# A change to a kernel

A Trainium2 kernel in raw Bass. Each change is traced through the code before it is run; then its result is given, and at the end why.

## The inputs

From the reference program:

~~~python
kernel_name = 'mk_xattn_ffn_d1_seqx_r4_f78b94'
~~~

The reference program's inputs, by name, type and shape:

~~~text
x: float32 [4, 512, 256]
ctx_1024: float32 [4, 1024, 256]
mask_BxS2_ik0: int32 [4, 1024]
L0_xattn_w_q: float32 [256, 256]
L0_xattn_w_k: float32 [256, 256]
L0_xattn_w_v: float32 [256, 256]
L0_xattn_w_o: float32 [256, 256]
L0_ffn_ln1_weight: float32 [256]
L0_ffn_ln1_bias: float32 [256]
L0_ffn_ln2_weight: float32 [256]
L0_ffn_ln2_bias: float32 [256]
L0_ffn_qkv_weight: float32 [384, 256]
L0_ffn_proj_weight: float32 [256, 256]
L0_ffn_router_weight: float32 [8, 256]
L0_ffn_moe_w1: float32 [8, 256, 512]
L0_ffn_moe_w2: float32 [8, 512, 256]
~~~

## The kernel

This version passes the check below. Parts that the changes do not touch are left out, as marked.

~~~python
import numpy as np
import concourse.bass as bass
from concourse import mybir
from contextlib import ExitStack
F32 = mybir.dt.float32
F32R = mybir.dt.float32r
BF16 = mybir.dt.bfloat16
I32 = mybir.dt.int32
ALU = mybir.AluOpType
ACT = mybir.ActivationFunctionType
AX = mybir.AxisListType
P = 128
B, SQ, SK, D = 4, 512, 1024, 256
H, DK = 16, 16
KC = D // P
QT, KT = SQ // P, SK // P
NT = B * QT
EPS = 1e-5
# ... lines 19 to 27 stand in the diff
assert sum(MASK_PARTS) == MASKED * DK ** 0.5
def attention_jobs():
    def proj(b):
        jobs = [("xT", b)] + [("q", b, j) for j in range(QT)] + [("trq", b)]
# ... lines 32 to 71 stand in the diff
    def sb(name, shape, dt):
        return ctx.enter_context(nc.sbuf_tensor(name, shape, dt))
    def sem(name):
        return ctx.enter_context(nc.semaphore(name))
# ... lines 76 to 90 stand in the diff
    std = sb("std", [P, NT], F32)
    rstd = sb("rstd", [P, NT], F32)
    xT_hi = sb("xT_hi", [P, KC, SQ], F32R)
    xT_lo = sb("xT_lo", [P, KC, SQ], F32R)
    craw = sb("craw", [P, KC, 512], F32)
    c_hi = sb("c_hi", [P, KC, SK], F32R)
    c_lo = sb("c_lo", [P, KC, SK], F32R)
    rope_b = sb("rope_b", [P, 2, D], F32)
# ... lines 99 to 143 stand in the diff
        b, r = divmod(tile, QT + KT)
        return index[("trq", b) if r < QT else ("trk", b, (r - QT) // 4)]
    def piece_job(j):
        return 3 * j[1] + (0 if j[0] == "trq" else 1 + j[2])
    def pieces_stored(last, i):
        return sum(t % 2 == i for t in range(last + 1))
# ... lines 150 to 231 stand in the diff
        for i in range(2):
            nc.gpsimd.memset(vaug[i][:, :, :, DK:DK + 1], 1.0).then_inc(values_prepared, 1)
# ... lines 234 to 268 stand in the diff
                return
            act.wait_ge(pe_done, n + 1)
            src = wide[n % 2]
            if kind == "kv":
                b, kt = j[1:]
                if kt == 0:
                    if b < 2:
                        act.wait_ge(values_prepared, 3)
                    else:
                        act.wait_ge(pv_done, 32 * (b - 1))
                nc.scalar.activation(vaug[b % 2][:, kt, :, 0:DK],
                                     src[:, 1, 0:D].rearrange("p (h d) -> p h d", h=H), ACT.Copy).then_inc(act_done, 1)
                return
            if kind in ("xT", "oT"):
                m = last_before(n, ("q", "oP"))
                if m >= 0:
                    act.wait_ge(pe_done, m + 1)
# ... lines 286 to 298 stand in the diff
                act.wait_ge(pe_done, index[("out", quad - 1)] + 1)
# ... lines 300 to 317 stand in the diff
    def _(dve):
        steps = [0]
        def step(ins):
            steps[0] += 1
            ins.then_inc(dve_step, 1)
# ... lines 323 to 366 stand in the diff
            if kind in ("xT", "oT"):
                nc.vector.tensor_tensor(xT_lo[:, :, :], slot[:, :, :], xT_hi[:, :, :].bitcast(F32), ALU.subtract).then_inc(dve_done, 1)
                if kind == "xT" and j[1] + 1 < B:
                    key_tables(j[1] + 1)
                if j == ("xT", 0):
                    normalise(1)
                elif kind == "oT" and j[1] + 2 < B:
                    normalise(j[1] + 2)
            elif kind in ("q", "kv"):
                r = tile_number(j)
                if r >= 2:
                    before_last = [m for m in range(n) if jobs[m][0] in ("q", "kv")][-2]
                    dve.wait_ge(pool_done, pool_count(before_last))
                    if r >= 8:
                        dve.wait_ge(pe_done, transposed_by(r - 8) + 1)
                if kind == "q":
                    c, s = cos[:, j[2], :], sin[:, j[2], :]
                else:
# ... lines 385 to 406 stand in the diff
                if b > 0 and first == 0:
                    dve.wait_ge(pe_done, index[("oT", b - 1)] + 1)
                if j[1] > 0:
                    dve.wait_ge(dve_done, index[("out", j[1] - 1)] + 1)
                o = slot[:, 0, :].rearrange("p (q h e) -> p q h e", q=QT, e=32)
                step(nc.vector.reciprocal(rec[:, :].rearrange("p (q h e) -> p q h e", q=QT, e=1), o[:, :, :, DK:DK + 1]))
                settle()
                nc.vector.tensor_tensor(attn[:, :, first:first + 64].rearrange("p q (h d) -> p q h d", d=DK), o[:, :, :, 0:DK],
                                        rec[:, :].rearrange("p (q h e) -> p q h e", q=QT, e=1).to_broadcast([P, QT, 4, DK]),
                                        ALU.mult).then_inc(dve_done, 1)
            elif kind == "oP":
# ... lines 418 to 430 stand in the diff
        pe.wait_ge(values_prepared, 3)
        def project(out, hi, lo, t, w, cols=slice(0, D)):
            for i, (a, c) in enumerate(((hi, w_hi[w]), (hi, w_lo[w]), (lo, w_hi[w]))):
                for k in range(KC):
                    last = nc.tensor.matmul(out, a[:, k, P * t:P * t + P], c[:, k, cols],
                                            start=(i, k) == (0, 0), stop=(i, k) == (2, KC - 1))
            return last
        def job(j):
            n, kind = index[j], j[0]
            slot = wide[n % 2]
            if n >= 2:
                pe.wait_ge(dve_done, n - 1)
                if jobs[n - 2][0] == "kv":
                    pe.wait_ge(act_done, act_count(n - 2))
            if kind == "xT":
                pe.wait_ge(xn_set, QT * (j[1] + 1))
                for k in range(KC):
                    for t in range(QT):
                        last = nc.tensor.transpose(slot[:, k, P * t:P * t + P], xn[:, t, P * k:P * k + P], ident[:, :])
            elif kind == "q":
                if j[2] == 0:
                    m = index[("xT", j[1])]
                    pe.wait_ge(dve_done, m + 1)
                    pe.wait_ge(w_split, 1)
                last = project(slot[:, 0, 0:D], xT_hi, xT_lo, j[2], "q")
            elif kind == "kv":
                if j[2] == 0:
                    pe.wait_ge(c_split, j[1] + 1)
                    pe.wait_ge(w_split, 3)
                project(slot[:, 0, 0:D], c_hi, c_lo, j[2], "k")
                last = project(slot[:, 1, 0:D], c_hi, c_lo, j[2], "v")
            elif kind in ("trq", "trk"):
                b = j[1]
                first = (QT + KT) * b + (0 if kind == "trq" else QT + 4 * j[2])
                pe.wait_ge(pool_done, pool_count(last_before(n, ("q", "kv"))))
                for k in range(KC):
# ... lines 467 to 473 stand in the diff
                    last = nc.tensor.matmul(slot[:, k, :], qst[u % 3][0:R_MAX, h, P * qt:P * qt + P],
                                            kst[u % 3][0:R_MAX, h, 512 * k:512 * k + 512], start=True, stop=True)
# ... lines 476 to 482 stand in the diff
                    last = nc.tensor.transpose(slot[:, 0, P * qt:P * qt + P], outT[:, P * qt:P * qt + P], ident[:, :])
            elif kind == "oT":
                pe.wait_ge(dve_done, index[("out", 4 * j[1] + 3)] + 1)
                for k in range(KC):
                    for t in range(QT):
                        last = nc.tensor.transpose(slot[:, k, P * t:P * t + P], attn[:, t, P * k:P * k + P], ident[:, :])
            elif kind == "oP":
                pe.wait_ge(dve_done, index[("oT", j[1])] + 1)
                pe.wait_ge(w_split, 4)
# ... lines 492 to 507 stand in the diff
            if g % 32 == 0:
                pe.wait_ge(act_done, act_count(index[("kv", b, KT - 1)]))
            if kt == 0 and g > 0:
                pe.wait_ge(outT_set, g // 8)
            for hq in range(4):
                h = 4 * (g // 8 % 4) + hq
                last = nc.tensor.matmul(values[32 * hq:32 * hq + DK + 1, :], vaug[b % 2][:, kt, h, :], probs[:, (4 * g + hq) % NP, :],
                                        start=kt == 0, stop=kt == KT - 1)
# ... lines 516 to 528 stand in the diff
FC = F // P
REP = H // EH
QKV = D + 2 * EH * DK
LEAST = -3.4028234663852886e38
def expert_weights(nc, ctx, io):
    def sb(name, shape, dt):
        return ctx.enter_context(nc.sbuf_tensor(name, shape, dt))
    class Weights:
# ... lines 537 to 543 left out
        step = ctx.enter_context(nc.semaphore("expert_step"))
    return Weights
def load_expert(sp, nc, W, io, e):
    if e > 0:
        sp.wait_ge(W.split, e)
    sp.dma_start(W.raw1[:, :, :], io["w1"][e].rearrange("(k p) f -> p k f", p=P)).then_inc(W.arrived, 16)
    sp.dma_start(W.raw2[:, :, :], io["w2"][e].rearrange("(k p) d -> p k d", p=P)).then_inc(W.arrived, 16)
# ... lines 551 to 558 left out
def attention_and_router(nc, ctx, io, xt, y2_hi, y2_lo, gates, W, wide, narrow, values):
    def sb(name, shape, dt):
        return ctx.enter_context(nc.sbuf_tensor(name, shape, dt))
    def sem(name):
        return ctx.enter_context(nc.semaphore(name))
    ident = sb("ident2", [P, P], F32)
    wraw = sb("wraw2", [P, KC, QKV], F32)
# ... lines 566 to 570 left out
    stats, mv = sb("stats2", [P, NT, 6], F32), sb("mv2", [P, NT, 2], F32)
    varc, std, rstd = sb("varc2", [P, NT], F32), sb("std2", [P, NT], F32), sb("rstd2", [P, NT], F32)
# ... lines 573 to 586 left out
    which = sb("which", [P, NT, 8], mybir.dt.uint32)
    chosen = sb("chosen", [P, NT, E_], F32)
    const_in, wraw_in, w_split = sem("const_in2"), sem("wraw_in2"), sem("w_split2")
    var_set, std_set = sem("var_set2"), sem("std_set2")
# ... lines 591 to 596 left out
    dve_step = sem("dve_step2")
    def turn_full(turn):
        return 2 * min(turn + 1, 4) + max(0, min(turn + 1 - 4, 4)) + 2 * max(0, turn + 1 - 8)
    block = ctx.enter_context(nc.Block())
# ... lines 601 to 603 left out
    def _(sp):
        sp.dma_start(ident[:, :], io["ident"]).then_inc(const_in, 16)
        sp.dma_start(lncol[:, :, :], io["lncol"]).then_inc(const_in, 16)
        sp.dma_start(iota[:, :], io["iota"]).then_inc(const_in, 16)
        for n, (name, raw, _, _) in enumerate(weights):
            if n > 0:
                sp.wait_ge(w_split, n)
            sp.dma_start(raw, io[name].rearrange("(k p) n -> p k n", p=P)).then_inc(wraw_in, 16)
        for e in range(2):
            load_expert(sp, nc, W, io, e)
    @block.gpsimd
    def _(pool):
        for e in range(2):
            split_expert(pool, nc, W, e)
        pool.wait_ge(x2_set, 1)
        nc.gpsimd.tensor_tensor(xt[:, :, :], xt[:, :, :], h0[:, :, :], ALU.add).then_inc(residual_set, 1)
# ... lines 620 to 655 left out
        steps = [0]
        def step(ins):
            steps[0] += 1
            ins.then_inc(dve_step, 1)
        def settle():
            dve.wait_ge(dve_step, steps[0])
        def statistics(k, src):
            for t in range(NT):
                step(nc.vector.bn_stats(stats[:, t, :], src[:, t, :]))
            settle()
            for t in range(NT):
                step(nc.vector.bn_aggr(mv[:, t, :], stats[:, t, :]))
            settle()
            nc.vector.tensor_scalar_add(varc[:, :], mv[:, :, 1], EPS).then_inc(var_set, 1)
            dve.wait_ge(std_set, k + 1)
            step(nc.vector.reciprocal(rstd[:, :], std[:, :]))
            settle()
# ... lines 673 to 688 left out
        for n, (_, raw, hi, lo) in enumerate(weights):
# ... lines 690 to 724 left out
        step(nc.vector.tensor_reduce(topv, by_head, axis=AX.X, op=ALU.max))
# ... lines 726 to 728 left out
        step(nc.vector.tensor_reduce(denv, by_head, axis=AX.X, op=ALU.add))
# ... lines 730 to 787 left out
        for i, dst in ((0, gates), (1, chosen)):
# ... lines 789 to 848 left out
def experts(nc, ctx, io, xt, y2_hi, y2_lo, gates, W, wide, narrow, values, out):
    def sb(name, shape, dt):
        return ctx.enter_context(nc.sbuf_tensor(name, shape, dt))
    def sem(name):
        return ctx.enter_context(nc.semaphore(name))
# ... lines 854 to 864 left out
    block = ctx.enter_context(nc.Block())
    @block.sync
    def _(sp):
        for e in range(2, E_):
            load_expert(sp, nc, W, io, e)
        for c in range(NCH):
            sp.wait_ge(summed, TC * (chunks - NCH + c + 1))
            sp.dma_start(out[CH * c:CH * c + CH, :].rearrange("(t p) d -> p t d", p=P), xt[:, TC * c:TC * c + TC, :]).then_inc(stored, 16)
        sp.wait_ge(stored, 16 * NCH)
    @block.gpsimd
    def _(pool):
        for e in range(2, E_):
            pool.wait_ge(down_ready, TC * NCH * (e - 1))
            split_expert(pool, nc, W, e)
    @block.scalar
    def _(act):
        for m in range(chunks):
            for f in range(FC):
                act.wait_ge(up_ready, FC * m + f + 1)
                if m >= 2:
                    act.wait_ge(parts_set, FC * (m - 2) + f + 1)
                nc.scalar.activation(hid[m % 2][:, f, :], up_banks[f], ACT.Gelu_apprx_tanh).then_inc(gelu_done, 1)
    @block.vector
    def _(dve):
        def split(m):
            i = m % 2
            if m >= 2:
                dve.wait_ge(down_ready, TC * (m - 1))
            for f in range(FC):
                dve.wait_ge(gelu_done, FC * m + f + 1)
                nc.vector.tensor_copy(hid_hi[i][:, f, :], hid[i][:, f, :]).then_inc(hi_set, 1)
            for f in range(FC):
                dve.wait_ge(hi_set, FC * m + f + 1)
                nc.vector.tensor_tensor(hid_lo[i][:, f, :], hid[i][:, f, :], hid_hi[i][:, f, :].bitcast(F32), ALU.subtract).then_inc(parts_set, 1)
        split(0)
        for m in range(chunks):
            if m + 1 < chunks:
                split(m + 1)
            e, c = divmod(m, NCH)
            for j in range(TC):
                t = TC * c + j
                dve.wait_ge(down_ready, TC * m + j + 1)
                if e > 0:
                    dve.wait_ge(summed, TC * (m - NCH) + j + 1)
                nc.vector.scalar_tensor_tensor(out=xt[:, t, :], in0=down_banks[j][:, 0:D], scalar=gates[:, t, e:e + 1],
                                               in1=xt[:, t, :], op0=ALU.mult, op1=ALU.add).then_inc(summed, 1)
    @block.tensor
    def _(pe):
        def up(m):
# ... lines 914 to 917 left out
            for f in range(FC):
# ... lines 919 to 921 left out
                for i, (w, y) in enumerate(((W.w1_hi, y2_hi), (W.w1_hi, y2_lo), (W.w1_lo, y2_hi))):
                    for k in range(KC):
                        last = nc.tensor.matmul(up_banks[f], w[e % 2][:, k, rows], y[:, k, cols], start=(i, k) == (0, 0), stop=(i, k) == (2, KC - 1))
                last.then_inc(up_ready, 1)
        def down(m):
            e, i = m // NCH, m % 2
            pe.wait_ge(parts_set, FC * (m + 1))
            for j in range(TC):
# ... lines 930 to 933 left out
                for h, w in ((hid_hi, W.w2_hi), (hid_hi, W.w2_lo), (hid_lo, W.w2_hi)):
                    for f in range(FC):
                        last = nc.tensor.matmul(down_banks[j][:, 0:D], h[i][:, f, toks], w[e % 2][:, f, :], start=n == 0, stop=n == 3 * FC - 1)
                        n += 1
                last.then_inc(down_ready, 1)
        up(0)
        for m in range(chunks):
            if m + 1 < chunks:
                up(m + 1)
            down(m)
def tables():
# ... lines 945 to 952 stand in the diff
def program(nc, io, out):
    with ExitStack() as ctx:
        xt = ctx.enter_context(nc.sbuf_tensor("xt", [P, NT, D], F32))
        wide = [ctx.enter_context(nc.psum_tensor(f"wide{i}", [P, 2, 512], F32)) for i in range(2)]
        narrow = [ctx.enter_context(nc.psum_tensor(f"narrow{i}", [P, 512], F32)) for i in range(3)]
        values = ctx.enter_context(nc.psum_tensor("values", [P, 512], F32))
        with ExitStack() as part:
            cross_attention(nc, part, io, xt, wide, narrow, values)
        y2_hi = ctx.enter_context(nc.sbuf_tensor("y2_hi", [P, KC, NT * P], F32R))
        y2_lo = ctx.enter_context(nc.sbuf_tensor("y2_lo", [P, KC, NT * P], F32R))
# ... lines 963 to 967 left out
            experts(nc, part, io, xt, y2_hi, y2_lo, gates, W, wide, narrow, values, out)
def kernel(**inputs):
    import concourse.bacc as _bacc
    from concourse.bass_utils import run_bass_kernel_spmd as _run
    a = {k: np.asarray(v) for k, v in inputs.items()}
    T = np.ascontiguousarray
    arrays = {
        "x": T(a["x"].reshape(B * SQ, D)),
# ... lines 976 to 982 stand in the diff
        "w1": T(a["L0_ffn_moe_w1"]),
        "w2": T(a["L0_ffn_moe_w2"]),
        "lncol": T(np.stack([a["L0_ffn_ln1_weight"], a["L0_ffn_ln1_bias"], a["L0_ffn_ln2_weight"],
                             a["L0_ffn_ln2_bias"]]).reshape(4, KC, P).transpose(2, 0, 1)),
        **tables(),
    }
    nc = _bacc.Bacc("TRN2", target_bir_lowering=False, num_devices=1)
    io = {n: nc.dram_tensor("in_" + n, v.shape, mybir.dt.from_np(v.dtype), kind="ExternalInput").ap() for n, v in arrays.items()}
# ... lines 991 to 994 left out
~~~

## The check

Each version is built for the chip and then run in the instruction-level simulator with its race detector on. The run must end, and the outputs must be finite and agree with the reference within bounds. A version can fail by a data race, a semaphore race, a deadlock, NaN or inf, wrong values, a read of memory that it has not written, or a refusal by the build. The simulator fills memory that was never written with NaN and refuses most reads of bytes that still belong to an earlier tile.

## Change 1, to the kernel above

~~~diff
--- before.py
+++ after.py
@@ -19,9 +19,11 @@
 MASKED = -10000.0
 HH = H // 2
 UNITS = 2 * B
-Q_PIECES = (0, 0, 1, 1, 0, 2)
-K_PIECES = (0, 1, 0, 1, 2, 0)
-R_MASK = len(Q_PIECES) * DK
+CD = D // HH
+QUADS = 2 * UNITS
+GROUPS = QUADS * KT
+PIECE_RUNS = ((0, 3), (1, 2), (2, 1))
+R_MASK = sum(n for _, n in PIECE_RUNS) * DK
 R_MAX = R_MASK + 2
 R_ALL = R_MAX + 3
 MASK_PARTS = (-39936.0, -64.0)
@@ -32,40 +34,39 @@
         for g in range(2):
             jobs += [("kv", b, g * 4 + j) for j in range(4)] + [("trk", b, g)]
         return jobs
-    def maxes(u):
-        return [("max", u, h, qt) for qt in range(QT) for h in range(HH)]
-    cost = {"xT": 1.2, "q": .85, "kv": 1.3, "trq": 1.2, "trk": 1.2, "max": 1.13, "mxt": .7,
-            "out": .8, "oT": 1.2, "oP": 2.6}
-    before = proj(0) + maxes(0) + [("mxt", 0)]
-    places = []
-    for u in range(UNITS):
-        b, c = divmod(u, 2)
-        work = []
-        if c == 0:
-            m = maxes(u + 1)
-            work = m[:16] + (proj(b + 1) if b + 1 < B else []) + m[16:] + [("mxt", u + 1)]
-        elif b + 1 < B:
-            work = maxes(u + 1) + [("mxt", u + 1)]
-        total, spent, i = sum(cost[j[0]] for j in work), 0.0, 0
-        for g in range(16):
-            now = []
-            G = 16 * u + g
-            if g % 8 == 1 and G > 8:
-                now.append(("out", G // 8 - 1))
-            if g == 3 and c == 0 and b > 0:
-                now.append(("oT", b - 1))
-            if g == 4 and c == 0 and b > 0:
-                now.append(("oP", b - 1))
-            while i < len(work) and spent < total * (g + 1) / 15.5:
-                now.append(work[i])
-                spent += cost[work[i][0]]
-                i += 1
-            places.append(now)
-        places[-1] += work[i:]
-    after = [("out", 2 * UNITS - 1), ("oT", B - 1), ("oP", B - 1)]
+    def maxes(quad):
+        return [("max", quad, h, qt) for h in range(4) for qt in range(QT)] + [("mxt", quad)]
+    cost = {"xT": 1.5, "q": .85, "kv": 1.4, "trq": 2., "trk": 2., "max": 1.13, "mxt": 2.}
+    before = proj(0) + maxes(0)
+    places = [[] for _ in range(GROUPS)]
+    for b in range(B):
+        work = maxes(4 * b + 1)
+        if b + 1 < B:
+            coming = proj(b + 1)[1:]
+            second = maxes(4 * b + 2)
+            work += second[:4] + coming[:10] + second[4:] + coming[10:] + maxes(4 * b + 3) + maxes(4 * b + 4)
+        else:
+            work += maxes(4 * b + 2) + maxes(4 * b + 3)
+        first = max(32 * b - LEAD, 0)
+        last = 32 * b + 32 - LEAD if b + 1 < B else GROUPS - 8 - LEAD
+        total, spent = sum(cost[j[0]] for j in work), 0.0
+        for j in work:
+            places[first + int(spent / total * (last - first))].append(j)
+            spent += cost[j[0]]
+    for quad in range(QUADS - 1):
+        places[8 * quad + 9].append(("out", quad))
+    for b in range(B - 1):
+        places[32 * b + 3].insert(0, ("xT", b + 1))
+        places[32 * b + 33].append(("oT", b))
+        places[32 * b + 34].insert(0, ("oP", b))
+    after = [("out", QUADS - 1), ("oT", B - 1), ("oP", B - 1)]
     jobs = before + [j for now in places for j in now] + after
     index = {j: n for n, j in enumerate(jobs)}
+    for b in range(B - 1):
+        assert index[("oT", b)] < index[("oP", b)] < index.get(("xT", b + 2), len(jobs))
+        assert index[("xT", b + 1)] < index[("q", b + 1, 0)] and index[("xT", b + 1)] < index[("out", 4 * b)]
     return index, before, places, after
+LEAD = 4
 def cross_attention(nc, ctx, io, xt, wide, narrow, values):
     index, before, places, after = attention_jobs()
     jobs = sorted(index, key=index.get)
@@ -76,15 +77,14 @@
     ident = sb("ident", [P, P], F32)
     w_hi = {w: sb(f"w{w}_hi", [P, KC, D], F32R) for w in "qkvo"}
     w_lo = {w: sb(f"w{w}_lo", [P, KC, D], F32R) for w in "qkvo"}
-    cos = sb("cos", [P, KT, DK], F32)
-    sin = sb("sin", [P, KT, DK], F32)
+    cos = sb("cos", [P, KT, CD], F32)
+    sin = sb("sin", [P, KT, CD], F32)
     mcol_i = sb("mcol_i", [P, B * KT], I32)
     mcol = sb("mcol", [P, B * KT], F32)
-    kcos = sb("kcos", [P, 2, KT, DK], F32)
-    ksin = sb("ksin", [P, 2, KT, DK], F32)
+    kcos = sb("kcos", [P, 2, KT, CD], F32)
+    ksin = sb("ksin", [P, 2, KT, CD], F32)
     mcoef = sb("mcoef", [2 * B, 1], F32)
     mrow = sb("mrow", [2 * B, SK], BF16)
-    ones = sb("ones", [8, 512], BF16)
     stats = sb("stats", [P, NT, 6], F32)
     mv = sb("mv", [P, NT, 2], F32)
     varc = sb("varc", [P, NT], F32)
@@ -99,45 +99,48 @@
     roped = sb("roped", [P, 8, D], F32)
     pieces = sb("pieces", [P, 2, 3, KC, 512], BF16)
     rest = sb("rest", [P, KC, 512], F32)
-    wraw = rest[:, :, 0:D]
     qst = [sb(f"qst{i}", [R_ALL, HH, SQ], BF16) for i in range(3)]
     kst = [sb(f"kst{i}", [R_ALL, HH, SK], BF16) for i in range(3)]
-    mx = [sb(f"mx{i}", [P, QT * HH], F32) for i in range(2)]
-    mxp = sb("mxp", [HH, 3, SQ], BF16)
+    mx = [sb(f"mx{i}", [P, QT * 4], F32) for i in range(2)]
+    mxp = sb("mxp", [4, 3, SQ], BF16)
     vaug = [sb(f"vaug{i}", [P, KT, H, DK + 1], F32) for i in range(2)]
-    NP = 8
+    NP = 7
     probs = sb("probs", [P, NP, SQ], F32)
-    mrow_i = probs[0:2 * B, 0:2, :].rearrange("r a n -> r (a n)").bitcast(I32)
+    wraw = {w: probs[:, n, :].rearrange("p (k d) -> p k d", k=KC) for n, w in enumerate("qkvo")}
+    mrow_i = probs[0:2 * B, 4:6, :].rearrange("r a n -> r (a n)").bitcast(I32)
+    ones = probs[0:8, 6, 0:256].bitcast(BF16)
     outT = sb("outT", [P, SQ], F32)
     rec = sb("rec", [P, 16], F32)
     attn = sb("attn", [P, QT, D], F32)
     xn = attn
     aT_hi, aT_lo = xT_hi, xT_lo
-    q_dram = nc.dram_tensor("q_pieces", [B, KC, 3, P, SQ], BF16, kind="Internal").ap()
-    m_dram = nc.dram_tensor("m_pieces", [UNITS, HH, 3, SQ], BF16, kind="Internal").ap()
-    k_dram = nc.dram_tensor("k_pieces", [B, KC, 3, P, SK], BF16, kind="Internal").ap()
+    q_dram = nc.dram_tensor("q_pieces", [B, 3, KC, P, SQ], BF16, kind="Internal").ap()
+    m_dram = nc.dram_tensor("m_pieces", [QUADS, 4, 3, SQ], BF16, kind="Internal").ap()
+    k_dram = nc.dram_tensor("k_pieces", [B, 3, KC, P, SK], BF16, kind="Internal").ap()
     x_in = [sem(f"x_in{b}") for b in range(B)]
     w_in, tab_in, c_in = sem("w_in"), sem("tab_in"), sem("c_in")
     ones_set, ones_in = sem("ones_set"), sem("ones_in")
     stack_in = [sem(f"stack_in{i}") for i in range(3)]
-    maxrow_in, maxrow_out = sem("maxrow_in"), sem("maxrow_out")
+    maxrow_in, maxrow_out = [sem(f"maxrow_in{i}") for i in range(2)], sem("maxrow_out")
     pieces_out = [sem(f"pieces_out{i}") for i in range(2)]
-    w_split, c_split, mask_set = sem("w_split"), sem("c_split"), sem("mask_set")
+    w_split, c_high, c_split, mask_set = sem("w_split"), sem("c_high"), sem("c_split"), sem("mask_set")
     var_set, std_set, xn_set, values_prepared = sem("var_set"), sem("std_set"), sem("xn_set"), sem("values_prepared")
-    dve_step, pool_step = sem("dve_step"), sem("pool_step")
+    dve_step = sem("dve_step")
     pe_done, dve_done, act_done, pool_done = sem("pe_done"), sem("dve_done"), sem("act_done"), sem("pool_done")
     score_ready, exp_done, pv_done, outT_set = sem("score_ready"), sem("exp_done"), sem("pv_done"), sem("outT_set")
-    STACK = 16 * (len(Q_PIECES) + len(K_PIECES) + 1)
+    STACK = 16 * (2 * len(PIECE_RUNS) + 1)
     SPLIT = ("xT", "trq", "trk", "mxt", "oT")
     ACT_KINDS = SPLIT + ("kv",)
-    POOL_KINDS = ("q", "kv", "trq", "trk", "mxt")
-    PIECED = ("trq", "trk", "mxt")
+    POOL_KINDS = ("q", "kv", "trq", "trk")
+    PIECED = ("trq", "trk")
     def act_count(n):
         return sum(j[0] in ACT_KINDS for j in jobs[:n + 1])
     def pool_count(n):
         return sum(j[0] in POOL_KINDS for j in jobs[:n + 1])
     def last_before(n, kinds):
         return max((m for m in range(n) if jobs[m][0] in kinds), default=-1)
+    high_context = {("trk", b, 1): 2 * b + 2 for b in range(B - 1)}
+    high_context |= {("mxt", max(4 * b - 1, 0)): 2 * b + 3 for b in range(B - 1)}
     def tile_number(j):
         return j[1] * (QT + KT) + (j[2] if j[0] == "q" else QT + j[2])
     def transposed_by(tile):
@@ -150,82 +153,87 @@
     block = ctx.enter_context(nc.Block())
     @block.sync
     def _(sp):
-        for b in range(B):
+        def load_x(b):
             sp.dma_start(xt[:, QT * b:QT * b + QT, :],
                          io["x"][SQ * b:SQ * b + SQ, :].rearrange("(t p) d -> p t d", p=P)).then_inc(x_in[b], 16)
+        def load_context(i):
+            if i > 0:
+                sp.wait_ge(c_split, i)
+            sp.dma_start(craw[:, :, :], io["ctxT"][:, 512 * i:512 * i + 512].rearrange("(k p) t -> p k t", p=P)).then_inc(c_in, 16)
+        def load_stack(u):
+            b, c = divmod(u, 2)
+            if u >= 3:
+                sp.wait_ge(score_ready, 64 * (u - 2))
+            row = 0
+            for piece, n in PIECE_RUNS:
+                rows = slice(row, row + DK * n)
+                sp.dma_start(qst[u % 3][rows, :, :].rearrange("r h t -> r (h t)"),
+                             q_dram[b, piece, c].rearrange("(d h) t -> d (h t)", h=HH)
+                             .unsqueeze(0).to_broadcast([n, DK, HH * SQ])).then_inc(stack_in[u % 3], 16)
+                sp.dma_start(kst[u % 3][rows, :, :].rearrange("r h t -> r (h t)"),
+                             k_dram[b, 0:n, c].rearrange("a (d h) t -> a d (h t)", h=HH)).then_inc(stack_in[u % 3], 16)
+                row += DK * n
+            sp.dma_start(kst[u % 3][R_MASK:R_MAX, :, :],
+                         mrow[2 * b:2 * b + 2, :].unsqueeze(1).to_broadcast([2, HH, SK])).then_inc(stack_in[u % 3], 16)
+        def load_max_rows(quad):
+            u, h = quad // 2, 4 * (quad % 2)
+            sp.wait_ge(dve_done, index[("mxt", quad)] + 1)
+            sp.dma_start(m_dram[quad], mxp[:, :, :]).then_inc(maxrow_out, 16)
+            sp.wait_ge(maxrow_out, 16 * (quad + 1))
+            if quad >= 2:
+                sp.wait_ge(score_ready, 32 * (quad - 2) + 1)
+            sp.dma_start(qst[u % 3][R_MAX:R_ALL, h:h + 4, :], m_dram[quad].rearrange("h a t -> a h t")).then_inc(maxrow_in[quad % 2], 16)
+        def store_pieces(j):
+            sp.wait_ge(pool_done, pool_count(index[j]))
+            dst = q_dram[j[1]] if j[0] == "trq" else k_dram[j[1]][:, :, :, 512 * j[2]:512 * j[2] + 512]
+            sp.dma_start(dst.rearrange("a c p t -> p (a c) t"),
+                         pieces[:, piece_job(j) % 2, :, :, :].rearrange("p a c t -> p (a c) t")).then_inc(pieces_out[piece_job(j) % 2], 16)
+        def stacks(b):
+            store_pieces(("trq", b))
+            store_pieces(("trk", b, 0))
+            store_pieces(("trk", b, 1))
+            for i in range(2):
+                sp.wait_ge(pieces_out[i], 16 * pieces_stored(3 * b + 2, i))
+            load_stack(2 * b)
+            load_stack(2 * b + 1)
+        load_x(0)
+        load_context(0)
         for dst, name in ((ident[:, :], "ident"), (mcol_i[:, :], "mask_col"), (mrow_i, "mask_row"), (mcoef[:, :], "mask_coef")):
             sp.dma_start(dst, io[name]).then_inc(tab_in, 16)
         sp.dma_start(cos[:, :, :], io["cos"]).then_inc(tab_in, 16)
         sp.dma_start(sin[:, :, :], io["sin"]).then_inc(tab_in, 16)
-        def load_context(i):
-            if i > 0:
-                sp.wait_ge(c_split, i)
-            sp.dma_start(craw[:, :, :], io["ctxT"][:, 512 * i:512 * i + 512].rearrange("(k p) t -> p k t", p=P)).then_inc(c_in, 16)
-        load_context(0)
-        sp.wait_ge(ones_set, 1)
+        for b in range(1, B):
+            load_x(b)
+        load_context(1)
+        load_context(2)
+        sp.wait_ge(ones_in, 6 * 16)
+        sp.wait_ge(mask_set, 1)
+        stacks(0)
+        load_max_rows(0)
+        load_context(3)
+        for b in range(B):
+            load_max_rows(4 * b + 1)
+            load_max_rows(4 * b + 2)
+            if b + 1 < B:
+                stacks(b + 1)
+                if b + 2 < B:
+                    load_context(2 * b + 4)
+                load_max_rows(4 * b + 3)
+                if b + 2 < B:
+                    load_context(2 * b + 5)
+                load_max_rows(4 * b + 4)
+        load_max_rows(QUADS - 1)
+    @block.gpsimd
+    def _(pool):
+        nc.gpsimd.memset(ones[:, :], 1.0).then_inc(ones_set, 1)
         for i in range(3):
             for st, n in ((qst[i], HH), (kst[i], 2 * HH)):
-                sp.dma_start(st[R_MASK:R_ALL, :, :].rearrange("r h (a n) -> r (h a) n", n=512),
-                             ones[0:R_ALL - R_MASK, :].unsqueeze(1).to_broadcast([R_ALL - R_MASK, n, 512])).then_inc(ones_in, 16)
-        sp.wait_ge(ones_in, 6 * 16)
-        sp.wait_ge(mask_set, 1)
-        def load_stack(u):
-            b, c = divmod(u, 2)
-            if u >= 3:
-                sp.wait_ge(score_ready, 64 * (u - 2))
-            for g in range(len(Q_PIECES)):
-                rows = slice(DK * g, DK * g + DK)
-                sp.dma_start(qst[u % 3][rows, :, :],
-                             q_dram[b, c, Q_PIECES[g]].rearrange("(h d) t -> d h t", h=HH)).then_inc(stack_in[u % 3], 16)
-                sp.dma_start(kst[u % 3][rows, :, :],
-                             k_dram[b, c, K_PIECES[g]].rearrange("(h d) t -> d h t", h=HH)).then_inc(stack_in[u % 3], 16)
-            sp.dma_start(kst[u % 3][R_MASK:R_MAX, :, :],
-                         mrow[2 * b:2 * b + 2, :].unsqueeze(1).to_broadcast([2, HH, SK])).then_inc(stack_in[u % 3], 16)
-        def load_max_rows(u):
-            sp.wait_ge(pool_done, pool_count(index[("mxt", u)]))
-            sp.dma_start(m_dram[u], mxp[:, :, :]).then_inc(maxrow_out, 16)
-            sp.wait_ge(maxrow_out, 16 * (u + 1))
-            sp.dma_start(qst[u % 3][R_MAX:R_ALL, :, :], m_dram[u].rearrange("h a t -> a h t")).then_inc(maxrow_in, 16)
-        def store_pieces(j):
-            sp.wait_ge(pool_done, pool_count(index[j]))
-            for c in range(KC):
-                if j[0] == "trq":
-                    dst = q_dram[j[1], c]
-                else:
-                    dst = k_dram[j[1], c][:, :, 512 * j[2]:512 * j[2] + 512]
-                sp.dma_start(dst.rearrange("a p t -> p a t"), pieces[:, piece_job(j) % 2, :, c, :]).then_inc(pieces_out[piece_job(j) % 2], 16)
-        load_context(1)
-        for b in range(B):
-            store_pieces(("trq", b))
-            store_pieces(("trk", b, 0))
-            if b + 1 < B:
-                load_context(2 * b + 2)
-            store_pieces(("trk", b, 1))
-            if b + 1 < B:
-                load_context(2 * b + 3)
-            for i in range(2):
-                sp.wait_ge(pieces_out[i], 32 * pieces_stored(3 * b + 2, i))
-            load_stack(2 * b)
-            if b > 0:
-                load_max_rows(2 * b - 1)
-            load_stack(2 * b + 1)
-            load_max_rows(2 * b)
-        load_max_rows(UNITS - 1)
-    @block.gpsimd
-    def _(pool):
-        steps = [0]
-        def step(ins):
-            steps[0] += 1
-            ins.then_inc(pool_step, 1)
-            pool.wait_ge(pool_step, steps[0])
-        nc.gpsimd.memset(ones[:, :], 1.0).then_inc(ones_set, 1)
+                pool.wait_ge(ones_set, 1)
+                pool.dma_start(st[R_MASK:R_ALL, :, :].rearrange("r h (a n) -> r (h a) n", n=512),
+                               ones[0:R_ALL - R_MASK, :].unsqueeze(1).to_broadcast([R_ALL - R_MASK, n, 512])).then_inc(ones_in, 16)
         def split_context(i):
-            b, g = divmod(i, 2)
-            part = slice(512 * g, 512 * g + 512)
-            pool.wait_ge(c_in, 16 * (i + 1))
-            if b > 0:
-                pool.wait_ge(pe_done, index[("kv", b - 1, 4 * g + 3)] + 1)
-            step(nc.gpsimd.tensor_copy(c_hi[:, :, part], craw[:, :, :]))
+            part = slice(512 * (i % 2), 512 * (i % 2) + 512)
+            pool.wait_ge(c_high, i + 1)
             nc.gpsimd.tensor_tensor(c_lo[:, :, part], craw[:, :, :], c_hi[:, :, part].bitcast(F32), ALU.subtract).then_inc(c_split, 1)
         split_context(0)
         split_context(1)
@@ -234,35 +242,27 @@
         def job(j):
             n, kind = index[j], j[0]
             if kind not in POOL_KINDS:
+                if j in high_context:
+                    split_context(high_context[j])
                 return
             pool.wait_ge(dve_done, n + 1)
             if kind in ("q", "kv"):
                 r = tile_number(j)
                 nc.gpsimd.tensor_tensor(roped[:, r % 8, :], roped[:, r % 8, :], rope_b[:, r % 2, :], ALU.add).then_inc(pool_done, 1)
                 return
-            if kind == "mxt":
-                mid, low, r1 = mxp[:, 1, :], mxp[:, 2, :], rest[0:HH, 0, :]
-            else:
-                i = piece_job(j) % 2
-                mid, low, r1 = pieces[:, i, 1, :, :], pieces[:, i, 2, :, :], rest[:, :, :]
-            step(nc.gpsimd.tensor_copy(mid, r1))
-            nc.gpsimd.tensor_tensor(low, r1, mid, ALU.subtract).then_inc(pool_done, 1)
-            if kind == "trk" and j[1] + 1 < B:
-                split_context(2 * (j[1] + 1) + j[2])
-        for j in before:
+            i = piece_job(j) % 2
+            nc.gpsimd.tensor_tensor(pieces[:, i, 2, :, :], rest[:, :, :], pieces[:, i, 1, :, :], ALU.subtract).then_inc(pool_done, 1)
+            if j in high_context:
+                split_context(high_context[j])
+        for j in jobs:
             job(j)
-        for g in range(16 * UNITS):
-            for j in places[g]:
-                job(j)
     @block.scalar
     def _(act):
-        for n, w in enumerate("qkvo"):
-            if n >= 1:
-                act.wait_ge(w_split, n)
-            act.dma_start(wraw, io["w" + w].rearrange("(k p) n -> p k n", p=P)).then_inc(w_in, 16)
-            if n == 0:
-                act.wait_ge(var_set, 1)
-                nc.scalar.activation(std[:, :], varc[:, :], ACT.Sqrt).then_inc(std_set, 1)
+        for w in "qkvo":
+            act.dma_start(wraw[w], io["w" + w].rearrange("(k p) n -> p k n", p=P)).then_inc(w_in, 16)
+        for i, tiles in enumerate((slice(0, QT), slice(QT, NT))):
+            act.wait_ge(var_set, i + 1)
+            nc.scalar.activation(std[:, tiles], varc[:, tiles], ACT.Sqrt).then_inc(std_set, 1)
         def job(j):
             n, kind = index[j], j[0]
             if kind not in ACT_KINDS:
@@ -286,13 +286,19 @@
                 dst, src = xT_hi[:, :, :], src[:, :, :]
             elif kind in ("trq", "trk"):
                 if piece_job(j) >= 2:
-                    act.wait_ge(pieces_out[piece_job(j) % 2], 32 * (piece_job(j) // 2))
+                    act.wait_ge(pieces_out[piece_job(j) % 2], 16 * (piece_job(j) // 2))
                 dst, src = pieces[:, piece_job(j) % 2, 0, :, :], src[:, :, :]
             else:
                 if j[1] > 0:
                     act.wait_ge(maxrow_out, 16 * j[1])
-                dst, src = mxp[:, 0, :], src[0:HH, 0, :]
+                dst, src = mxp[:, 0, :], src[0:4, 0, :]
             nc.scalar.activation(dst, src, ACT.Copy).then_inc(act_done, 1)
+        def exponential(g, hq):
+            n = 4 * g + hq
+            act.wait_ge(score_ready, n + 1)
+            if n >= NP:
+                act.wait_ge(pv_done, (n - NP) // 4 + 1)
+            nc.scalar.activation(probs[:, n % NP, :], narrow[n % 3][:, :], ACT.Exp, scale=DK ** -0.5).then_inc(exp_done, 1)
         def take_out(quad):
             act.wait_ge(pv_done, 8 * (quad + 1))
             if quad >= 1:
@@ -300,18 +306,21 @@
             nc.scalar.activation(outT[:, :], values[:, :], ACT.Copy).then_inc(outT_set, 1)
         for j in before:
             job(j)
-        for g in range(16 * UNITS):
-            for hq in range(4):
-                n = 4 * g + hq
-                act.wait_ge(score_ready, n + 1)
-                if n >= NP:
-                    act.wait_ge(pv_done, (n - NP) // 4 + 1)
-                nc.scalar.activation(probs[:, n % NP, :], narrow[n % 3][:, :], ACT.Exp, scale=DK ** -0.5).then_inc(exp_done, 1)
+        for g in range(GROUPS):
+            now = places[g]
+            exponential(g, 0)
+            exponential(g, 1)
+            for j in now[0:1]:
+                job(j)
+            exponential(g, 2)
             if g % 8 == 0 and g > 0:
                 take_out(g // 8 - 1)
-            for j in places[g]:
+            for j in now[1:2]:
                 job(j)
-        take_out(2 * UNITS - 1)
+            exponential(g, 3)
+            for j in now[2:]:
+                job(j)
+        take_out(QUADS - 1)
         for j in after:
             job(j)
     @block.vector
@@ -323,44 +332,63 @@
         def settle():
             dve.wait_ge(dve_step, steps[0])
         nc.vector.memset(values[:, :], 0.0).then_inc(values_prepared, 1)
-        for b in range(B):
-            dve.wait_ge(x_in[b], 16)
-            for t in range(QT * b, QT * b + QT):
-                step(nc.vector.bn_stats(stats[:, t, :], xt[:, t, :]))
-        settle()
-        for t in range(NT):
-            step(nc.vector.bn_aggr(mv[:, t, :], stats[:, t, :]))
-        settle()
-        nc.vector.tensor_scalar_add(varc[:, :], mv[:, :, 1], EPS).then_inc(var_set, 1)
-        for n, w in enumerate("qkvo"):
-            dve.wait_ge(w_in, 16 * (n + 1))
-            step(nc.vector.tensor_copy(w_hi[w][:, :, :], wraw))
+        def statistics(batches):
+            for b in batches:
+                dve.wait_ge(x_in[b], 16)
+                for t in range(QT * b, QT * b + QT):
+                    step(nc.vector.bn_stats(stats[:, t, :], xt[:, t, :]))
             settle()
-            nc.vector.tensor_tensor(w_lo[w][:, :, :], wraw, w_hi[w][:, :, :].bitcast(F32), ALU.subtract).then_inc(w_split, 1)
-        dve.wait_ge(tab_in, 96)
-        step(nc.vector.tensor_scalar(mcol[:, :], mcol_i[:, :], 0.0, None, ALU.not_equal))
-        nc.vector.tensor_scalar(mrow[:, :], mrow_i, 0.0, mcoef[:, 0:1], ALU.is_equal, ALU.mult).then_inc(mask_set, 1)
-        settle()
+            tiles = slice(QT * batches[0], QT * batches[-1] + QT)
+            for t in range(tiles.start, tiles.stop):
+                step(nc.vector.bn_aggr(mv[:, t, :], stats[:, t, :]))
+            settle()
+            nc.vector.tensor_scalar_add(varc[:, tiles], mv[:, tiles, 1], EPS).then_inc(var_set, 1)
+        def deviations(i, tiles):
+            dve.wait_ge(std_set, i + 1)
+            step(nc.vector.reciprocal(rstd[:, tiles], std[:, tiles]))
+            settle()
+        def split_weight(w):
+            step(nc.vector.tensor_copy(w_hi[w][:, :, :], wraw[w]))
+            settle()
+            nc.vector.tensor_tensor(w_lo[w][:, :, :], wraw[w], w_hi[w][:, :, :].bitcast(F32), ALU.subtract).then_inc(w_split, 1)
         def key_tables(b):
             for out, table in ((kcos, cos), (ksin, sin)):
                 step(nc.vector.tensor_tensor(out[:, b % 2, :, :], table[:, :, :],
-                                             mcol[:, KT * b:KT * b + KT].unsqueeze(2).to_broadcast([P, KT, DK]), ALU.mult))
-        key_tables(0)
-        dve.wait_ge(std_set, 1)
-        step(nc.vector.reciprocal(rstd[:, :], std[:, :]))
-        settle()
+                                             mcol[:, KT * b:KT * b + KT].unsqueeze(2).to_broadcast([P, KT, CD]), ALU.mult))
         def normalise(b):
             for t in range(QT):
                 nc.vector.tensor_scalar(xn[:, t, :], xt[:, QT * b + t, :], mv[:, QT * b + t, 0:1],
                                         rstd[:, QT * b + t:QT * b + t + 1], ALU.subtract, ALU.mult).then_inc(xn_set, 1)
+        def high_part(i):
+            b, g = divmod(i, 2)
+            dve.wait_ge(c_in, 16 * (i + 1))
+            if b > 0:
+                dve.wait_ge(pe_done, index[("kv", b - 1, 4 * g + 3)] + 1)
+            nc.vector.tensor_copy(c_hi[:, :, 512 * g:512 * g + 512], craw[:, :, :]).then_inc(c_high, 1)
+        statistics([0])
+        dve.wait_ge(w_in, 64)
+        split_weight("q")
+        deviations(0, slice(0, QT))
         normalise(0)
+        high_part(0)
+        split_weight("k")
+        split_weight("v")
+        statistics(list(range(1, B)))
+        dve.wait_ge(tab_in, 96)
+        step(nc.vector.tensor_scalar(mcol[:, :], mcol_i[:, :], 0.0, None, ALU.not_equal))
+        nc.vector.tensor_scalar(mrow[:, :], mrow_i, 0.0, mcoef[:, 0:1], ALU.is_equal, ALU.mult).then_inc(mask_set, 1)
+        high_part(1)
+        settle()
+        key_tables(0)
+        split_weight("o")
+        deviations(1, slice(QT, NT))
         def job(j):
             n, kind = index[j], j[0]
             slot = wide[n % 2]
             dve.wait_ge(pe_done, n + 1)
             if kind in SPLIT:
                 dve.wait_ge(act_done, act_count(n))
-            if kind in PIECED:
+            if kind in PIECED or kind == "mxt":
                 m = last_before(n, PIECED)
                 if m >= 0:
                     dve.wait_ge(pool_done, pool_count(m))
@@ -385,22 +413,30 @@
                     c, s = kcos[:, j[1] % 2, j[2], :], ksin[:, j[1] % 2, j[2], :]
                     if j[2] == 0:
                         settle()
-                a = roped[:, r % 8, :].rearrange("p (h d) -> p h d", h=H)
-                rot = rope_b[:, r % 2, :].rearrange("p (h i two) -> p h i two", h=H, two=2)
-                swapped = slot[:, 0, 0:D].rearrange("p (h i two) -> p h i two", h=H, two=2)[:, :, :, ::-1]
-                nc.vector.tensor_tensor(a, slot[:, 0, 0:D].rearrange("p (h d) -> p h d", h=H),
-                                        c.unsqueeze(1).to_broadcast([P, H, DK]), ALU.mult)
+                a = roped[:, r % 8, :].rearrange("p (d h) -> p d h", h=HH)
+                rot = rope_b[:, r % 2, :].rearrange("p (i two h) -> p i two h", two=2, h=HH)
+                swapped = slot[:, 0, 0:D].rearrange("p (i two h) -> p i two h", two=2, h=HH)[:, :, ::-1, :]
+                nc.vector.tensor_tensor(a, slot[:, 0, 0:D].rearrange("p (d h) -> p d h", h=HH),
+                                        c.unsqueeze(2).to_broadcast([P, CD, HH]), ALU.mult)
                 nc.vector.tensor_tensor(rot, swapped, s.rearrange("p (i two) -> p i two", two=2)
-                                        .unsqueeze(1).to_broadcast([P, H, DK // 2, 2]), ALU.mult).then_inc(dve_done, 1)
+                                        .unsqueeze(3).to_broadcast([P, CD // 2, 2, HH]), ALU.mult).then_inc(dve_done, 1)
             elif kind in ("trq", "trk"):
-                nc.vector.tensor_tensor(rest[:, :, :], slot[:, :, :], pieces[:, piece_job(j) % 2, 0, :, :], ALU.subtract).then_inc(dve_done, 1)
+                part = pieces[:, piece_job(j) % 2, :, :, :]
+                step(nc.vector.tensor_tensor(rest[:, :, :], slot[:, :, :], part[:, 0, :, :], ALU.subtract))
+                settle()
+                nc.vector.tensor_copy(part[:, 1, :, :], rest[:, :, :]).then_inc(dve_done, 1)
             elif kind == "mxt":
-                nc.vector.tensor_tensor(rest[0:HH, 0, :], slot[0:HH, 0, :], mxp[:, 0, :], ALU.subtract).then_inc(dve_done, 1)
+                left = rest[0:4, 0, :]
+                step(nc.vector.tensor_tensor(left, slot[0:4, 0, :], mxp[:, 0, :], ALU.subtract))
+                settle()
+                step(nc.vector.tensor_copy(mxp[:, 1, :], left))
+                settle()
+                nc.vector.tensor_tensor(mxp[:, 2, :], left, mxp[:, 1, :], ALU.subtract).then_inc(dve_done, 1)
             elif kind == "max":
-                u, h, qt = j[1:]
-                if u >= 2 and h == 0 and qt == 0:
-                    dve.wait_ge(pe_done, index[("mxt", u - 2)] + 1)
-                nc.vector.tensor_reduce(mx[u % 2][:, HH * qt + h:HH * qt + h + 1], slot[:, :, :], axis=AX.XY, op=ALU.max,
+                quad, h, qt = j[1:]
+                if quad >= 2 and h == 0 and qt == 0:
+                    dve.wait_ge(pe_done, index[("mxt", quad - 2)] + 1)
+                nc.vector.tensor_reduce(mx[quad % 2][:, 4 * qt + h:4 * qt + h + 1], slot[:, :, :], axis=AX.XY, op=ALU.max,
                                         negate=True).then_inc(dve_done, 1)
             elif kind == "out":
                 b, first = j[1] // 4, 64 * (j[1] % 4)
@@ -418,13 +454,10 @@
                 b = j[1]
                 xb = xt[:, QT * b:QT * b + QT, :]
                 nc.vector.tensor_tensor(xb, slot[:, :, :].rearrange("p k (t d) -> p (k t) d", d=D), xb, ALU.add).then_inc(dve_done, 1)
-        for j in before:
+        for j in jobs:
             job(j)
-        for g in range(16 * UNITS):
-            for j in places[g]:
-                job(j)
-        for j in after:
-            job(j)
+            if j in high_context:
+                high_part(high_context[j])
     @block.tensor
     def _(pe):
         pe.wait_ge(tab_in, 96)
@@ -467,7 +500,8 @@
                     for t in range(4):
                         last = nc.tensor.transpose(slot[:, k, P * t:P * t + P], roped[:, (first + t) % 8, P * k:P * k + P], ident[:, :])
             elif kind == "max":
-                u, h, qt = j[1:]
+                quad, h, qt = j[1:]
+                u, h = quad // 2, 4 * (quad % 2) + h
                 if h == 0 and qt == 0:
                     pe.wait_ge(stack_in[u % 3], STACK * (u // 3 + 1))
                 for k in range(2):
@@ -476,7 +510,7 @@
             elif kind == "mxt":
                 pe.wait_ge(dve_done, n)
                 for qt in range(QT):
-                    last = nc.tensor.transpose(slot[0:HH, 0, P * qt:P * qt + P], mx[j[1] % 2][:, HH * qt:HH * qt + HH], ident[:, :])
+                    last = nc.tensor.transpose(slot[0:4, 0, P * qt:P * qt + P], mx[j[1] % 2][:, 4 * qt:4 * qt + 4], ident[:, :])
             elif kind == "out":
                 pe.wait_ge(outT_set, j[1] + 1)
                 for qt in range(QT):
@@ -492,16 +526,15 @@
                 for t in range(QT):
                     last = project(slot[:, t // 2, D * (t % 2):D * (t % 2) + D], aT_hi, aT_lo, t, "o")
             last.then_inc(pe_done, 1)
-        def scores(g):
-            u, quad, kt = g // 16, g // 8 % 2, g % 8
-            if g % 16 == 0:
-                pe.wait_ge(maxrow_in, 16 * (u + 1))
-            for hq in range(4):
-                n, h = 4 * g + hq, 4 * quad + hq
-                if n >= 3:
-                    pe.wait_ge(exp_done, n - 2)
-                nc.tensor.matmul(narrow[n % 3][:, :], kst[u % 3][0:R_ALL, h, P * kt:P * kt + P],
-                                 qst[u % 3][0:R_ALL, h, :], start=True, stop=True).then_inc(score_ready, 1)
+        def score(g, hq):
+            u, quad, kt = g // 16, g // 8, g % 8
+            n, h = 4 * g + hq, 4 * (quad % 2) + hq
+            if kt == 0 and hq == 0:
+                pe.wait_ge(maxrow_in[quad % 2], 16 * (quad // 2 + 1))
+            if n >= 3:
+                pe.wait_ge(exp_done, n - 2)
+            nc.tensor.matmul(narrow[n % 3][:, :], kst[u % 3][0:R_ALL, h, P * kt:P * kt + P],
+                             qst[u % 3][0:R_ALL, h, :], start=True, stop=True).then_inc(score_ready, 1)
         def weigh(g):
             b, kt = g // 32, g % 8
             pe.wait_ge(exp_done, 4 * g + 4)
@@ -516,13 +549,21 @@
             last.then_inc(pv_done, 1)
         for j in before:
             job(j)
-        for g in range(16 * UNITS):
-            scores(g)
+        for g in range(GROUPS):
+            now = places[g]
+            score(g, 0)
+            score(g, 1)
+            for j in now[0:1]:
+                job(j)
+            score(g, 2)
             if g >= 1:
                 weigh(g - 1)
-            for j in places[g]:
+            for j in now[1:2]:
                 job(j)
-        weigh(16 * UNITS - 1)
+            score(g, 3)
+            for j in now[2:]:
+                job(j)
+        weigh(GROUPS - 1)
         for j in after:
             job(j)
 E_, F, EH = 8, 512, 4
@@ -945,8 +986,7 @@
     inv = 1.0 / np.float32(10000.0) ** (np.arange(0, DK, 2, dtype=np.float32) / DK)
     ang = np.repeat(np.arange(SK, dtype=np.float32)[:, None] * inv.astype(np.float32)[None, :], 2, axis=-1)
     sign = np.where(np.arange(DK) % 2 == 0, -1.0, 1.0).astype(np.float32)
-    c = np.cos(ang).reshape(KT, P, DK).transpose(1, 0, 2)
-    s = (np.sin(ang) * sign).reshape(KT, P, DK).transpose(1, 0, 2)
+    c, s = (np.tile(v, (1, CD // DK)).reshape(KT, P, CD).transpose(1, 0, 2) for v in (np.cos(ang), np.sin(ang) * sign))
     return {"cos": np.ascontiguousarray(c), "sin": np.ascontiguousarray(s), "ident": np.eye(P, dtype=np.float32),
             "iota": np.tile(np.arange(E_, dtype=np.float32), (P, 1)),
             "mask_coef": np.tile(np.array(MASK_PARTS, np.float32), B)[:, None]}
@@ -976,7 +1016,8 @@
         "ctxT": T(a["ctx_1024"].reshape(B * SK, D).T),
         "mask_col": T(a["mask_BxS2_ik0"].reshape(B * KT, P).T),
         "mask_row": T(np.repeat(a["mask_BxS2_ik0"], 2, axis=0)),
-        **{"w" + w: T(a["L0_xattn_w_" + w].T) for w in "qkvo"},
+        **{"w" + w: T(a["L0_xattn_w_" + w].reshape(2, HH, DK, D).transpose(3, 0, 2, 1).reshape(D, D)) for w in "qk"},
+        **{"w" + w: T(a["L0_xattn_w_" + w].T) for w in "vo"},
         "wqkv": T(a["L0_ffn_qkv_weight"].T),
         "wproj": T(a["L0_ffn_proj_weight"].T),
         "router": T(a["L0_ffn_router_weight"].T),
~~~

### Trace

1. Hunks in order.
- Constants: `CD`=32, `QUADS`=16, `GROUPS`=128, `PIECE_RUNS`; `R_MASK` stays 6·16=96.
- Jobs: maxima become per quad and placement changes, with `LEAD`=4.
- Buffers: the tables widen to 32 columns. `wraw` and `ones` become views of `probs`, `mrow_i` moves to slots 4-5 of it, and `NP`=7. `mx` and `mxp` shrink.
- DRAM pieces are reordered. `maxrow_in` is paired, `c_high` is added and `pool_step` removed.
- SP: new load order, merged stores, 7 stack DMAs per unit.
- Pool: fills the ones rows, does only the low parts, and drops `mxt`.
- ACT and PE: jobs are interleaved between the four scores.
- DVE: prologue split, `high_part`, middle pieces, head-minor rope.
- Host: `wq` and `wk` permuted, tables tiled.

2. Aliases in `probs`. Weights use slots 0-3 (512 fp32 each), `mrow_i` slots 4-5, `ones` 256 fp32 of slot 6, which is 512 bf16. Are they dead before exp n=0..6? The first score follows the `before` jobs, whose DVE side follows `split_weight("o")` and the `mrow` write. SP passes `sp.wait_ge(ones_in, 6 * 16)` before any stack, and PE needs the stacks for max. Exp waits `score_ready`. Pool waits `ones_set` before its DMAs, and DVE waits the full `w_in` 64 and `tab_in` 96. Closed.

3. Space. The four tables grow 512+512+1024+1024 = 3072 B. One `probs` slot saves 2048, `ones` 1024 and `mx` 128. The net is −128 B.

4. Layout. Host columns become c·128+d·8+h. `a` views the row as (32, 8); each table row is two copies of 16. `swapped` reverses `two`, matching the alternating sign. After transpose, partition d·8+h is opened by `"(d h) t -> d (h t)"`, giving row d and free (h, t). The (h t) merge is legal since h steps exactly SK or SQ. Runs give q0 with k0,k1,k2; q1 with k0,k1; q2 with k0, the same six products as before.

5. Stack DMA shapes. The destination is [48, 4096] and the source [3, 16, 4096] for q; k is alike with 8192. Element counts match, and rows 16a+d agree with the source's order. The Trainium skill does not say whether the builder compares ranks; a small refusal risk stays. The SBUF side keeps partitions in dim 0.

6. Stack semaphores. Per unit there are 6+1 DMAs, so 112 = `STACK`. Load u=3 waits `score_ready` 64, after all reads of unit 0, and PE's earlier wait on `stack_in[0]` has passed. Later loads of a slot follow alike.

7. Pieces. Each store is now one increment of 16. Job 5 waits `pieces_out[1]` for 32 (pieces 1, 3). Piece 3 is stored in `stacks(1)` after `load_max_rows(2)`; mxt 2 precedes trk(1,1). Job 8 waits 64 (0,2,4,6), with piece 6 stored after mxt 6, also earlier. DVE writes the middle part after `act_done`, so after the prior store.

8. Context. Does `kv` see its `c_lo`, given the weak `pe.wait_ge(c_split, j[1] + 1)`? For b=0, trk(0,0) waits a pool count that follows `split_context(1)`. For b=1, splits 2 and 3 follow trk(0,1) and mxt 0, both before q(1,0) in Pool order, and trq(1) waits for pool's q adds. Each Q7 core finishes its share of one instruction before the next, so that count implies the splits. For b=2 and b=3 mxt 3 and mxt 7 precede the q jobs. `craw` is reloaded only after `c_split`, which follows `c_high`.

9. Deadlock question: DVE stops in `high_part` right after trk(b+1,1), awaiting a context that SP loads only after `stacks(b+1)`, and that waits on scores. Total cost is 4·20.08+20.6 = 100.92.
For b=0, trk(1,1) has spent 58.76, place int(16.30)=16. `load_stack(3)` needs score 64, complete at g=15. Closed.
For b=1 the place is 28+int(18.63)=46, while `load_stack(5)` needs 64·3=192, the last score of g=47. DVE is therefore stopped before that score. After trk = job n, PE job n+1 waits `dve_done` n, and n+2 waits n+1; both hold. Job n+3 would stop.
Place 47 holds maxima at 60.76, 61.89 and 63.02 (19.27, 19.62, 19.98), three jobs. PE issues the first after score 1, the second after `weigh(46)`, then `score(g, 3)`, and only then the third. Score 191 needs `exp_done` 189; exp 188 needs `pv_done` 46, from `weigh(45)`. The maxima need unit 3, already loaded. So 192 is reached and SP proceeds. Narrow, but closed.
For b=2 no trk triggers `high_part`.

10. Other high parts. After mxt 0, `load_context(3)` needs c_split 3 from the split after trk(0,1). After mxt 3 and mxt 7, SP needs only that mxt's `dve_done`, its DMA and earlier scores (33, 161). mxt 3 lies at place 21, mxt 7 at 52. Closed.

11. Maximum rows. quad 2 waits score 1, proving PE passed the first wait on `maxrow_in[0]`. quad 6 rewrites qst[0] after score 129, past unit 0. mxt 1, 2, 3, 4 sit at 5, 14, 21 and about 27, before g=8, 16, 24, 32. In the last batch mxt 13, 14, 15 fall near 99, 107, 115, before 104, 112, 120. ACT rewrites `mxp` only after `maxrow_out`.

12. Exp with seven slots. For 4g+2 the wait is g−1, `weigh(g-2)`; for 4g+3 it is g, `weigh(g-1)`, issued by PE after score 2 and before score 3. `take_out` at g=8 waits pv_done 8 from `weigh(7)`, needing exps to 31. PE and ACT take jobs at matching points. `narrow[n%3]` waits `exp_done` n−2.

13. DVE chains. trk and mxt settle between dependent steps; `rest` waits Pool through `last_before(n, PIECED)`. mcol is settled before `key_tables(0)`. std_set and var_set counts 1, 2 match ACT's loop.

14. attn/xn. oT(0) at 33, oP(0) at 34, xT(2) inserted first at 35; q(2,0) has spent 24.6, place 28+7=35, after it. out(4) at 41 follows xT(2). vaug for kv(2,0), place 37, waits pv_done 32, reached at g=32. Closed.

15. Weighing. No fault is found. The riskiest new wait is DVE in `high_part(6)` against `load_stack(5)`, closed by `score(g, 3)` preceding `now[2:]` at g=47. The DMA rank mismatch is the remaining doubt. The forecast is a pass.

Verdict before the run: it passes the check (chance of passing: 80 in 100).

### Result

The version passed the check.

## Why change 1 passed

A near version failed with a semaphore race:

~~~text
SemaphoreRace: SP (I-147) increments semaphore 112:maxrow_in from 96 to 112 and is not ordered after PE (I-4671)'s wait for it >= 96, which can be met by SP (I-143) (incremented it to 96) and also by this update: on hardware the wait may pass after either.
~~~

From that version to this one (the hunks that bear on the fault; 4 others are left out):

~~~diff
--- before.py
+++ after.py
@@ -116,5 +122,5 @@
     ones_set, ones_in = sem("ones_set"), sem("ones_in")
     stack_in = [sem(f"stack_in{i}") for i in range(3)]
-    maxrow_in, maxrow_out = sem("maxrow_in"), sem("maxrow_out")
+    maxrow_in, maxrow_out = [sem(f"maxrow_in{i}") for i in range(2)], sem("maxrow_out")
     pieces_out = [sem(f"pieces_out{i}") for i in range(2)]
     w_split, c_high, c_split, mask_set = sem("w_split"), sem("c_high"), sem("c_split"), sem("mask_set")
@@ -175,5 +181,7 @@
             sp.dma_start(m_dram[quad], mxp[:, :, :]).then_inc(maxrow_out, 16)
             sp.wait_ge(maxrow_out, 16 * (quad + 1))
-            sp.dma_start(qst[u % 3][R_MAX:R_ALL, h:h + 4, :], m_dram[quad].rearrange("h a t -> a h t")).then_inc(maxrow_in, 16)
+            if quad >= 2:
+                sp.wait_ge(score_ready, 32 * (quad - 2) + 1)
+            sp.dma_start(qst[u % 3][R_MAX:R_ALL, h:h + 4, :], m_dram[quad].rearrange("h a t -> a h t")).then_inc(maxrow_in[quad % 2], 16)
         def store_pieces(j):
             sp.wait_ge(pool_done, pool_count(index[j]))
@@ -514,5 +531,5 @@
             n, h = 4 * g + hq, 4 * (quad % 2) + hq
             if kt == 0 and hq == 0:
-                pe.wait_ge(maxrow_in, 16 * (quad + 1))
+                pe.wait_ge(maxrow_in[quad % 2], 16 * (quad // 2 + 1))
             if n >= 3:
                 pe.wait_ge(exp_done, n - 2)
~~~

The place most likely to break is the pairing of the max-row DMA with PE's wait for it. By the message, the near version did not order SP's rows of quad 6 after PE's wait for quad 5; its placement of jobs is not printed. With the placement printed here, `mxt` 6 falls at place 44, after PE's wait at g = 40, so `sp.wait_ge(dve_done, index[("mxt", quad)] + 1)` would also order the two.

In the near version all quads share one `maxrow_in`. PE's wait for quad 5 is `16 * (quad + 1)` = 96, and the update from 96 to 112 belongs to quad 6. The message reports that the update is not ordered after PE's wait, and that either update can meet it. The rule behind the message: a later increment must be ordered after a wait that it could also meet, or after the increments that the wait counted.

This version uses `maxrow_in[quad % 2]`, so quad 6 never touches quad 5's semaphore. On the even semaphore, quad 4's wait is for 48, and quad 6 raises it to 64. SP first runs `sp.wait_ge(score_ready, 32 * (quad - 2) + 1)` = 129. Score 129 is the first of quad 4, and PE issues it only after passing that wait. The odd semaphore works the same way: quad 3 waits for score 33, the first of quad 1.

These waits close no cycle. For example, `mxt` 2, 3 and 4 fall at places 14, 21 and 27, ahead of g = 16, 24 and 32.

On a chip. No chip run of this version is shown, and a pass in the simulator leaves that open.

The trace in hindsight. The forecast was right. Step 11 decided the point that the near version missed, though it spelled out the semaphore order only for quad 2; odd quads close alike.

Step 10 is false in "SP needs only that mxt's `dve_done`, its DMA and earlier scores". `load_context(5)` and `load_context(7)` also wait for `c_split` 5 and 7. The splits after `("trk", 1, 1)` and `("trk", 2, 1)` supply them, so nothing breaks.

These recounts hold: 100.92, places 16 and 46, score 192 against the third job at g = 47, and −128 B. Step 5 left the ranks of the stack DMA as a guess about the builder; the result settles that it accepts them. Step 15 ranked `high_part(6)` as riskiest; its closure stands.

To carry over. When a DMA stream raises one counting semaphore for successive quads, check that each increment is ordered after every earlier wait it could also meet, or after the increments that such a wait counted. With two alternating semaphores, look for a producer wait that proves the consumer passed its wait two quads back, or that the increments which that wait counted have arrived.
